# A change to a kernel

A Trainium2 kernel in raw Bass. Each change is traced through the code before it is run; then its result is given, and at the end why.

## The inputs

The reference program's inputs, by name, type and shape:

~~~text
L0_attn_x: float32 [8, 256, 128]
L0_attn_Wz: float32 [128, 128]
L0_attn_bz: float32 [128]
L0_attn_Wh: float32 [128, 128]
L0_attn_bh: float32 [128]
L0_ffn_Wqkv: float32 [6, 128, 3072]
L0_ffn_q_scale: float32 [6, 64]
L0_ffn_k_scale: float32 [6, 64]
L0_ffn_Wo: float32 [6, 1024, 128]
L0_ffn_ln_g: float32 [6, 128]
L0_ffn_ln_b: float32 [6, 128]
L0_ffn_W1: float32 [6, 128, 682]
L0_ffn_b1: float32 [6, 682]
L0_ffn_W2: float32 [6, 341, 128]
L0_ffn_b2: float32 [6, 128]
L1_attn_Wqa: float32 [128, 64]
L1_attn_Wqb: float32 [64, 128]
L1_attn_Wkva: float32 [128, 32]
L1_attn_Wkvb: float32 [32, 64]
L1_attn_Wout: float32 [128, 128]
L1_attn_bout: float32 [128]
L1_ffn_W1: float32 [8, 128, 512]
L1_ffn_b1: float32 [8, 512]
L1_ffn_W2: float32 [8, 512, 128]
L1_ffn_b2: float32 [8, 128]
L1_ffn_Wg: float32 [128, 8]
L1_ffn_bg: float32 [8]
~~~

## The kernel

This version passes the check below. Parts that the changes do not touch are left out, as marked.

~~~python
import math
from contextlib import ExitStack
import numpy as np
import concourse.bass as bass
from concourse import mybir
from concourse.bass import ds
F32 = mybir.dt.float32
BF16 = mybir.dt.bfloat16
I32 = mybir.dt.int32
U32 = mybir.dt.uint32
ALU = mybir.AluOpType
ACT = mybir.ActivationFunctionType
AX = mybir.AxisListType
P = 128
D = 128
NB, SEQ = 8, 256
NT = SEQ // P
DEPTH = 6
HEADS, DH = 16, 64
INNER = HEADS * DH
WIN = 32
NWT = P // WIN
NW = SEQ // WIN
HH = HEADS // 2
HP = HH // 2
UPB = NT * 2
FF = int(D * 4 * 2 / 3)
FC = math.ceil(FF / P)
FSZ = [min(P, FF - P * c) for c in range(FC)]
QH, KVH, QL, KVL, QD = 16, 4, 64, 32, 8
GRP = QH // KVH
NE, DFF = 8, 512
EC = DFF // P
TILES = NB * NT
TG = 4
NGR = TILES // TG
GW = TG * P
EPS = 1e-5
NEG = -1e30
MAGIC = float(0x5F3759DF)
NR_STEPS = 11
WL_STEPS = NR_STEPS + 3
LN_STEPS = NR_STEPS + 4
CONST_COLS = {}
# ... lines 45 to 49 left out
CONST_N = _at
class Signal:
    def __init__(self, sem, per=1, credit=0):
        self.sem, self.per, self.credit = sem, per, credit
    def after(self, n, k=None):
        return (n + self.credit) * self.per + (self.per if k is None else k) if self.per > 1 else n + self.credit + 1
    def start(self, eng):
        if self.credit:
            eng.sem_inc(self.sem, self.credit * self.per)
def steps(eng, count, lag):
    for s in range(lag):
        yield s, (lambda d, s=s: s >= d)
    with eng.Fori(lag, count) as s:
        yield s, (lambda d: True)
    for s in range(count, count + lag):
        yield s, (lambda d, s=s: s - d < count)
def mixed_kernel(nc, A, out):
    with ExitStack() as ctx:
        def sb(name, shape, dt=F32):
            return ctx.enter_context(nc.sbuf_tensor(name, shape, dt))
        def sig(name, per=1, credit=0):
            return Signal(ctx.enter_context(nc.semaphore(name)), per, credit)
        bank = [ctx.enter_context(nc.psum_tensor(f"bank{i}", [P, 512], F32)) for i in range(8)]
        const = sb("const", [P, CONST_N])
        def cst(name):
            a, b = CONST_COLS[name]
            return const[:, a:b]
        ident = cst("ident")
        rot_base = cst("rot").rearrange("p (t k d) -> p t k d", t=NT, k=4)
# ... lines 79 to 83 left out
        xT = sb("xT", [P, NB * SEQ])
        uT = sb("uT", [P, (NB + 1) * SEQ])
        lnin = sb("lnin", [P, SEQ])
        lns = sb("lns", [P, SEQ])
        lnk = sb("lnk", [P, NT, P])
        lnx = sb("lnx", [P, NT, P])
# ... lines 90 to 107 left out
        rnt = sb("rnt", [P, HEADS])
        sc8 = sb("sc8", [P, UPB, HH])
        t1 = sb("t1", [P, 2, HH, DH])
        t2 = sb("t2", [P, 2, HH, DH])
# ... lines 112 to 115 left out
        kBD = sb("kBD", [P, 2, HP, 2, WIN + SEQ])
        vS = sb("vS", [P, UPB, 2, HP, DH])
        vBD = sb("vBD", [P, 2, NW, 2, HP, DH])
        mx = sb("mx", [P, 2, HH])
# ... lines 120 to 141 left out
        ZK = GRP * P // 32
# ... lines 143 to 147 left out
        cp = late[:, 3072:4608].rearrange("p (g k) -> p g k", g=3)
        cpT = [vS[:, i].rearrange("p e q d -> p (e q d)") for i in range(UPB)] + [t1[:, i].rearrange("p h d -> p (h d)") for i in range(2)]
        NTB = len(cpT)
        cos_ = t2[:, :, :, :].rearrange("p m h d -> p m (h d)")
        late = attT[:, :, :].rearrange("p c k -> p (c k)")
        con = late[:, 0:1024].rearrange("p (t k) -> p t k", t=NT)
        zs, za = (t1[:, i].rearrange("p h d -> p (h d)") for i in range(2))
        zb, hs = (t2[:, i].rearrange("p h d -> p (h d)") for i in range(2))
        wst, wmv = sb("wst", [P, TILES, 6]), sb("wmv", [P, TILES, 2])
        wve, wy, wt = sb("wve", [P, TILES]), sb("wy", [P, TILES]), sb("wt", [P, TILES])
        wnorm = attT[:, :, :].rearrange("p c k -> p (c k)").rearrange("p (t d) -> p t d", d=P)
        xn1 = vS[:, :, :, :, :].rearrange("p j e q d -> p (j e q d)")
        wg, bgb, b2e = sb("wg", [P, NE]), sb("bgb", [P, NE]), sb("b2e", [NE, D])
        dlg, dmx = sb("dlg", [P, TILES, NE]), sb("dmx", [P, TILES, 8])
        dix, dixf = sb("dix", [P, TILES, 8], U32), sb("dixf", [P, TILES, 2])
        ddiff, dexp, dden, dp = sb("ddiff", [P, TILES]), sb("dexp", [P, TILES]), sb("dden", [P, TILES]), sb("dp", [P, 2, TILES])
        dw = sb("dw", [P, 2, TILES, NE])
        dwT = xn1[0:NE, :]
        xnA = uT
        wA = sb("wA", [P, NB * NT, NE])
        acc = sb("acc", [P, NB * SEQ])
        late = vBD[:, :, :, :, :, :].rearrange("p h w e q d -> p (h w e q d)")
        w1e = late[:, 0:NE * DFF].rearrange("p (e f) -> p e f", e=NE)
        w2e = late[:, NE * DFF:2 * NE * DFF].rearrange("p (e c d) -> p e c d", e=NE, c=EC)
        eh = wqkv[:, 0:2 * EC * SEQ].rearrange("p (m c k) -> p m c k", m=2, c=EC)
        b1e = sb("b1e", [P, NE * EC])
        xtok = acc[:, :].rearrange("p (t d) -> p t d", d=D)
        ld_const, ld_x, ld_gru = sig("ld_const"), sig("ld_x"), sig("ld_gru")
        held = sig("held")
        ld_exp = sig("ld_exp")
        ld_tail, st_out = sig("ld_tail"), sig("st_out")
        cast_done = sig("cast_done")
        zeroed, zeroed_dve = sig("zeroed"), sig("zeroed_dve")
        x_turned, x_kept = sig("x_turned"), sig("x_kept")
        ln_in = sig("ln_in", credit=1)
        ln_t1 = sig("ln_t1", credit=1)
        ln_tok = sig("ln_tok", credit=1)
        ln_stats = sig("ln_stats", credit=1)
        ln_chain = sig("ln_chain", per=NR_STEPS + 3)
        ln_t2 = sig("ln_t2", credit=1)
        ln_out = sig("ln_out", credit=1)
        w_turn, w_keep, w_norm, w_back, w_out = (sig(x) for x in ("w_turn", "w_keep", "w_norm", "w_back", "w_out"))
        w_chain = sig("w_chain", per=WL_STEPS)
        zh_done, z_sig, gru_a, gru_b, gru_scan, gru_res = (
            sig(x) for x in ("zh_done", "z_sig", "gru_a", "gru_b", "gru_scan", "gru_res"))
        ld_wa = sig("ld_wa")
        tabs = sig("tabs")
        xs_in = sig("xs_in")
        q_mm, k_mm, v_mm = (sig(x, credit=1) for x in ("q_mm", "k_mm", "v_mm"))
        qt_mm, kt_mm, s_mm = (sig(x, credit=4) for x in ("qt_mm", "kt_mm", "s_mm"))
        pt_mm, o_mm, ot_mm = (sig(x, credit=4) for x in ("pt_mm", "o_mm", "ot_mm"))
        y_mm = sig("y_mm", credit=6)
        q_sq, k_sq, v_ev = (sig(x, credit=2) for x in ("q_sq", "k_sq", "v_ev"))
        qt_ev, kt_ev, p_exp, pt_ev, ot_ev = (sig(x, credit=4) for x in ("qt_ev", "kt_ev", "p_exp", "pt_ev", "ot_ev"))
        q_mul, k_mul = sig("q_mul", credit=2), sig("k_mul", credit=2)
        s_max, s_nb, p_sum, p_inv, o_norm = (sig(x, credit=4) for x in ("s_max", "s_nb", "p_sum", "p_inv", "o_norm"))
        ss_red = sig("ss_red", per=2, credit=2)
        nr_chain = sig("nr_chain", per=NR_STEPS, credit=2)
        sc_done = sig("sc_done", credit=2)
        u_res = sig("u_res", credit=6)
        sq_half, q_add, k_add, k_norm = (sig(x, credit=2) for x in ("sq_half", "q_add", "k_add", "k_norm"))
        v_dma = [sig(f"v_dma{j}", per=16 * (10 if j % NT == 0 else 8), credit=1) for j in range(UPB)]
        ld_wf = sig("ld_wf")
        h_mm, f_mm = sig("h_mm", per=FC, credit=2), sig("f_mm", credit=3)
        g_act, h_mul = sig("g_act", per=FC, credit=1), sig("h_mul", per=FC, credit=2)
        f_res = sig("f_res", credit=NB)
        add_u = sig("add_u")
        cswap = sig("cswap")
        lat_mm, lat_ev, c_pq, c_pk, c_pv = (sig(x, credit=2) for x in ("lat_mm", "lat_ev", "c_pq", "c_pk", "c_pv"))
# ... lines 217 to 227 left out
        TAIL_LOADS = 9 + KVH
        credited = {
            "pe": (ln_t1, ln_t2, q_mm, k_mm, v_mm, qt_mm, kt_mm, s_mm, pt_mm, o_mm, ot_mm, y_mm, h_mm, f_mm,
                   lat_mm, c_pq, c_pk, c_pv, c_s, c_pt, c_o, c_z, c_y, e_down),
            "act": (ln_out, ln_tok, q_sq, k_sq, v_ev, qt_ev, kt_ev, p_exp, pt_ev, ot_ev, g_act,
                    cv_ev, lat_ev, c_oev, c_exp, c_ptev, e_gelu),
            "dve": (ln_in, ln_stats, q_mul, k_mul, s_max, s_nb, p_sum, p_inv, o_norm,
                    ss_red, nr_chain, sc_done, u_res, h_mul, f_res,
                    c_mq, c_mk, c_max, c_nb, c_rz, c_nrm, c_res, e_acc),
            "pool": (sq_half, q_add, k_add, k_norm, c_cq, c_ck, c_cv),
            "sp": tuple(v_dma) + tuple(c_back),
        }
        LA_LOADS, LF_LOADS = 8, 10
        LN_F, LN_C = 0, DEPTH * NB
        def hold(eng):
            eng.sem_inc(held.sem, 1)
        def col(t, a):
            return t[:, a:a + 1]
        def wide_turn(pe, w, g, src, bank_):
            for t in range(TG):
                mm = pe.transpose(bank_[:, t * P:(t + 1) * P], src(g * TG + t), ident)
            mm.then_inc(w_turn.sem, 1)
        def wide_stats(dve, tok, g):
            for t in range(g * TG, (g + 1) * TG):
                ins = dve.bn_stats(wst[:, t, :], tok[:, t, :])
            return ins
        def wide_normalise(dve, w, tok):
            dve.wait_ge(w_chain.sem, w_chain.after(w, 1))
# ... lines 256 to 266 left out
        def wide_back(pe, w, g, bank_):
            pe.wait_ge(w_norm.sem, w_norm.after(NGR * w + g))
            for t in range(TG):
                mm = pe.transpose(bank_[:, t * P:(t + 1) * P], wnorm[:, g * TG + t, :], ident)
            mm.then_inc(w_back.sem, 1)
        def wide_out(act, w, g, bank_, dst):
            act.wait_ge(w_back.sem, w_back.after(NGR * w + g))
            act.activation(dst[:, g * GW:(g + 1) * GW], bank_[:, :], ACT.Copy).then_inc(w_out.sem, 1)
        def ln_turn_in(pe, i, src, dst):
            pe.wait_ge(ln_in.sem, ln_in.after(i))
            pe.wait_ge(ln_tok.sem, ln_tok.after(i - 1))
            for t in range(NT):
                mm = pe.transpose(dst[:, t * P:(t + 1) * P], src[:, t * P:(t + 1) * P], ident)
            mm.then_inc(ln_t1.sem, 1)
        def ln_keep(act, i, src):
            act.wait_ge(ln_t1.sem, ln_t1.after(i))
            act.wait_ge(ln_stats.sem, ln_stats.after(i - 1))
            act.activation(lnk[:, :, :].rearrange("p t d -> p (t d)"), src, ACT.Copy).then_inc(ln_tok.sem, 1)
        def ln_turn_out(pe, i, dst):
            pe.wait_ge(ln_stats.sem, ln_stats.after(i))
            pe.wait_ge(ln_out.sem, ln_out.after(i - 1))
            for t in range(NT):
                mm = pe.transpose(dst[:, t * P:(t + 1) * P], lnx[:, t, :], ident)
            mm.then_inc(ln_t2.sem, 1)
        def rsqrt(dve, y, v, tmp, chain, n, first, lo=0, hi=NR_STEPS):
            for k in range(lo, hi):
# ... lines 293 to 299 left out
                    ins = dve.tensor_tensor(tmp, y, y, ALU.mult)
                elif k % 3 == 0:
                    ins = dve.scalar_tensor_tensor(out=tmp, in0=tmp, scalar=-0.5, in1=v, op0=ALU.mult, op1=ALU.mult)
                else:
                    ins = dve.scalar_tensor_tensor(out=y, in0=tmp, scalar=1.5, in1=y, op0=ALU.add, op1=ALU.mult)
                ins.then_inc(chain.sem, 1)
        def ln_normalise(dve, i, lo=0, hi=LN_STEPS):
            for k in range(lo, hi):
                if k == 0:
                    dve.wait_ge(ln_tok.sem, ln_tok.after(i))
                    for t in range(NT):
                        ins = dve.bn_stats(lnst[:, t, :], lnk[:, t, :])
                    ins.then_inc(ln_chain.sem, 1)
                elif k == 1:
                    dve.wait_ge(ln_chain.sem, ln_chain.after(i, 1))
                    hold(dve)
                    for t in range(NT):
                        ins = dve.bn_aggr(lnmv[:, t, :], lnst[:, t, :])
                    ins.then_inc(ln_chain.sem, 1)
                elif k == 2:
                    dve.wait_ge(ln_chain.sem, ln_chain.after(i, 2))
                    dve.tensor_scalar(lnve[:, :], lnmv[:, :, 1], EPS, None, ALU.add).then_inc(ln_chain.sem, 1)
                elif k < 3 + NR_STEPS:
                    rsqrt(dve, lny[:, :], lnve[:, :], lnt[:, :], ln_chain, i, 3, k - 3, k - 2)
                else:
                    dve.wait_ge(ln_chain.sem, ln_chain.after(i))
                    dve.wait_ge(ln_t2.sem, ln_t2.after(i - 1))
                    for t in range(NT):
                        ins = dve.tensor_scalar(lnx[:, t, :], lnk[:, t, :], lnmv[:, t, 0:1], lny[:, t:t + 1],
                                                ALU.subtract, ALU.mult)
                    ins.then_inc(ln_stats.sem, 1)
        def seq_cols(b, n=SEQ, off=0):
            return ds(b * SEQ + off, n) if not isinstance(b, int) else slice(b * SEQ + off, b * SEQ + off + n)
        def shifted_copy(dve, dst, b):
            h = D // 2
            dve.tensor_copy(dst[0:h, :], uT[0:h, seq_cols(b)])
            return dve.tensor_copy(dst[h:D, 1:SEQ], uT[h:D, seq_cols(b, SEQ - 1)])
        L_T, L_S, L_P, L_O = 1, 2, 3, 4
        L_N = UPB + 1
        def units(eng, layer):
            for bs, live in steps(eng, NB, 2):
                B = layer * NB + bs
                n0 = B * UPB
                for j in range(UPB):
                    yield bs, B, j, (lambda d, j=j, live=live: live((d - j + UPB - 1) // UPB)), (lambda d, n0=n0, j=j: n0 + j - d)
        def at_end(bs, j):
            return isinstance(bs, int) and bs == NB + 1 and j == 2
        def attention_pe(pe, layer):
            for bs, B, j, live, unit in units(pe, layer):
                if live(0):
                    n, h, t = unit(0), j // NT, j % NT
                    if j == 0:
                        pe.wait_ge(xs_in.sem, xs_in.after(layer * (NB + 1) + bs))
                    xt = xs[:, t * P:(t + 1) * P]
                    pe.wait_ge(q_sq.sem, q_sq.after(n - 1))
                    pe.matmul(bank[0][:, :], xt, wqkv[:, h * 512:(h + 1) * 512], start=True, stop=True).then_inc(q_mm.sem, 1)
                    pe.wait_ge(k_mul.sem, k_mul.after(n - 1))
                    pe.matmul(bank[1][:, :], xt, wqkv[:, INNER + h * 512:INNER + (h + 1) * 512],
                              start=True, stop=True).then_inc(k_mm.sem, 1)
                if live(L_N + j) and j in (0, 3):
                    i = LN_F + B - 2
                    last = (layer + 1) * NB * UPB - 1
                    pe.wait_ge(v_ev.sem, v_ev.after(unit(1) if live(1) else last))
                    pe.wait_ge(u_res.sem, u_res.after(unit(L_O + 1) if live(L_O + 1) else last))
                    if j == 0:
                        ln_turn_in(pe, i, lns, bank[2][:, 0:SEQ])
                    else:
                        ln_turn_out(pe, i, bank[2][:, 0:SEQ])
                if live(L_P):
                    n = unit(L_P)
# ... lines 370 to 375 left out
                if live(L_O):
                    n = unit(L_O)
                    pe.wait_ge(o_norm.sem, o_norm.after(n))
                    if live(L_S):
                        pe.wait_ge(kt_ev.sem, kt_ev.after(unit(L_S)))
                    else:
                        pe.wait_ge(ot_ev.sem, ot_ev.after(n - 1))
                    for p in range(HP):
# ... lines 384 to 386 left out
                if live(0):
                    n = unit(0)
                    pe.wait_ge(v_ev.sem, v_ev.after(n - 1))
                    pe.wait_ge(u_res.sem, u_res.after(n - L_O - 1))
                    if j == 0:
                        if isinstance(bs, int) and bs == 0:
                            pe.wait_ge(f_res.sem, f_res.after(B - 1))
                    if j in (0, 3) and live(L_N + j):
                        read, i = (ln_tok if j == 0 else ln_out), LN_F + B - 2
                        pe.wait_ge(read.sem, read.after(i))
                    pe.matmul(bank[2][:, :], xt, wqkv[:, 2 * INNER + h * 512:2 * INNER + (h + 1) * 512],
                              start=True, stop=True).then_inc(v_mm.sem, 1)
                if live(L_S):
                    n = unit(L_S)
                    h, t = (j - L_S) % UPB // NT, (j - L_S) % NT
                    pe.wait_ge(qt_ev.sem, qt_ev.after(n))
                    pe.wait_ge(kt_ev.sem, kt_ev.after(n))
# ... lines 404 to 419 left out
                if live(L_P):
                    n = unit(L_P)
                    jj = (j - L_P) % UPB
                    h, t = jj // NT, jj % NT
                    pe.wait_ge(pt_ev.sem, pt_ev.after(n))
                    pe.wait_ge(v_dma[jj].sem, v_dma[jj].after(B if j >= L_P else B - 1))
                    pe.wait_ge(o_norm.sem, o_norm.after(n - 1))
                    for p in range(HP):
# ... lines 428 to 432 left out
                if live(L_T):
                    n, par = unit(L_T), (j - L_T) % 2
                    pe.wait_ge(k_norm.sem, k_norm.after(n))
                    pe.wait_ge(ot_ev.sem, ot_ev.after(n - 3))
                    for p in range(HP):
# ... lines 438 to 440 left out
                if live(L_O):
                    n, jj = unit(L_O), (j - L_O) % UPB
                    h, t = jj // NT, jj % NT
                    pe.wait_ge(ot_ev.sem, ot_ev.after(n))
                    pe.wait_ge(v_ev.sem, v_ev.after(unit(0) if live(0) else n))
                    pe.wait_ge(u_res.sem, u_res.after(n - 1))
                    if j in (0, 3) and live(L_N + j) and not live(0):
                        read, i = (ln_tok if j == 0 else ln_out), LN_F + B - 2
                        pe.wait_ge(read.sem, read.after(i))
                    for c in range(HP):
                        mm = pe.matmul(bank[2][:, 0:P], wo[:, h * HP + c, :], attT[:, h * HP + c, t * P:(t + 1) * P],
                                       start=(c == 0), stop=(c == HP - 1))
                    mm.then_inc(y_mm.sem, 1)
                if at_end(bs, j):
                    pe.wait_ge(ld_wf.sem, (layer + 1) * 16 * LF_LOADS)
                    mlp_up(pe, layer * NB, 0)
        def attention_act(act, layer):
            for bs, B, j, live, unit in units(act, layer):
                if live(0):
                    n = unit(0)
                    act.wait_ge(k_mm.sem, k_mm.after(n))
                    act.wait_ge(sq_half.sem, sq_half.after(n - 1))
                    act.activation(sq[:, HH:, :], bank[1][:, :].rearrange("p (h d) -> p h d", d=DH), ACT.Square).then_inc(k_sq.sem, 1)
                if live(L_N + j) and j == 0:
                    ln_keep(act, LN_F + B - 2, bank[2][:, 0:SEQ])
                if live(L_N + j) and j == 3:
                    act.wait_ge(ln_t2.sem, ln_t2.after(LN_F + B - 2))
                    act.wait_ge(ld_wf.sem, (layer + 1) * 16 * LF_LOADS)
                    act.activation(xnF[:, seq_cols(bs - 2)], bank[2][:, 0:SEQ], ACT.Identity, bias=lngb[:, 1:2],
                                   scale=lngb[:, 0:1]).then_inc(ln_out.sem, 1)
                if live(0):
# ... lines 472 to 482 left out
                if live(L_O):
                    n = unit(L_O)
                    jj = (j - L_O) % UPB
                    h, t = jj // NT, jj % NT
                    act.wait_ge(ot_mm.sem, ot_mm.after(n))
                    act.activation(attT[:, h * HP:(h + 1) * HP, t * P:(t + 1) * P],
                                   bank[4][:, :].rearrange("p (a b) -> p a b", a=HP), ACT.Copy).then_inc(ot_ev.sem, 1)
                if live(L_S):
# ... lines 491 to 494 left out
                    act.wait_ge(p_sum.sem, p_sum.after(n - 2))
                    for hd in range(HH):
                        ins = act.activation(pr[:, par, hd, :], bank[5][:, hd * 64:(hd + 1) * 64], ACT.Exp,
                                             scale=sc8[:, (j - L_S) % UPB, hd:hd + 1], bias=nbias[:, par, hd:hd + 1])
                    ins.then_inc(p_exp.sem, 1)
                if live(L_T):
                    n = unit(L_T)
                    jj = (j - L_T) % UPB
                    h, t = jj // NT, jj % NT
                    act.wait_ge(qt_mm.sem, qt_mm.after(n))
                    act.activation(qT[:, :, :].rearrange("p a b -> p (a b)"), bank[3][:, :], ACT.Copy).then_inc(qt_ev.sem, 1)
                    act.wait_ge(kt_mm.sem, kt_mm.after(n))
                    for e in range(2):
                        ins = act.activation(kBD[64 * e:64 * e + 64, h, :, e, WIN + t * P:WIN + (t + 1) * P],
                                             bank[4][64 * e:64 * e + 64, :].rearrange("p (a b) -> p a b", a=HP), ACT.Copy)
                    ins.then_inc(kt_ev.sem, 1)
                if at_end(bs, j):
                    act.preload_act_table(ACT.Gelu)
                    mlp_gelu(act, layer * NB)
        def attention_dve(dve, layer):
            dve.wait_ge(tabs.sem, layer + 1)
            for bs, B, j, live, unit in units(dve, layer):
                def factors(lag, lo, hi):
                    if live(lag):
                        if lo == 0:
                            n = unit(lag)
                            dve.wait_ge(ss_red.sem, ss_red.after(n, 2))
                            dve.wait_ge(k_norm.sem, k_norm.after(n - 1))
                            dve.wait_ge(sc_done.sem, sc_done.after(n - 1))
                        rsqrt(dve, rn[:, :], ss[:, :], rnt[:, :], nr_chain, unit(lag), 0, lo, hi)
                def norm(at, lo, hi):
                    if j == at and live(L_N + j):
                        ln_normalise(dve, LN_F + B - 2, lo, hi)
                if j == 0 and live(L_N + j):
                    dve.wait_ge(u_res.sem, u_res.after(unit(L_N)))
                    dve.wait_ge(ln_t1.sem, ln_t1.after(LN_F + B - 3))
                    shifted_copy(dve, lns, bs - 2).then_inc(ln_in.sem, 1)
                t = j % NT
                for m, (mm, mul, add) in enumerate(((q_mm, q_mul, q_add), (k_sq, k_mul, k_add))):
                    if live(0):
                        n = unit(0)
                        src = bank[m][:, :].rearrange("p (h d) -> p h d", d=DH)
                        swp = bank[m][:, :].rearrange("p (h s d) -> p h s d", h=HH, s=2)[:, :, ::-1, :]
                        tab = rot[:, t, 2 * m:2 * m + 2, :]
                        dve.wait_ge(mm.sem, mm.after(n))
                        dve.wait_ge(add.sem, add.after(n - 1))
                        dve.tensor_tensor(t1[:, m], src, tab[:, 0, :].unsqueeze(1).broadcast_to([P, HH, DH]), ALU.mult)
                    factors(L_T, 4 + 2 * m, 5 + 2 * m)
                    if live(0):
                        dve.tensor_tensor(t2[:, m].rearrange("p h (s d) -> p h s d", s=2), swp,
                                          tab[:, 1, :].rearrange("p (s d) -> p s d", s=2).unsqueeze(1).broadcast_to([P, HH, 2, DH // 2]),
                                          ALU.mult).then_inc(mul.sem, 1)
                    factors(L_T, 5 + 2 * m, 6 + 2 * m)
                if live(L_P):
                    n, par = unit(L_P), (j - L_P) % 2
                    dve.wait_ge(p_exp.sem, p_exp.after(n))
                    dve.tensor_reduce(psm[:, par, :], pr[:, par], AX.X, ALU.add).then_inc(p_sum.sem, 1)
                norm(1, 5, 6)
                norm(2, 10, 11)
                factors(L_T, 8, 9)
                if live(L_P):
                    dve.wait_ge(p_sum.sem, p_sum.after(n))
                    dve.wait_ge(o_norm.sem, o_norm.after(n - 2))
                    dve.reciprocal(rinv[:, par, :], psm[:, par, :]).then_inc(p_inv.sem, 1)
                norm(1, 6, 7)
                norm(2, 11, 12)
                factors(L_T, 9, NR_STEPS)
                if live(L_S):
                    n, par = unit(L_S), (j - L_S) % 2
                    dve.wait_ge(s_mm.sem, s_mm.after(n))
                    dve.tensor_reduce(mx[:, par, :], bank[5][:, :].rearrange("p (h k) -> p h k", h=HH), AX.X, ALU.max).then_inc(s_max.sem, 1)
                if live(L_S):
# ... lines 567 to 569 left out
                    dve.scalar_tensor_tensor(out=nbias[:, par, :], in0=mx[:, par, :], scalar=-1.0,
                                             in1=sc8[:, (j - L_S) % UPB, :], op0=ALU.mult, op1=ALU.mult).then_inc(s_nb.sem, 1)
                norm(1, 7, 8)
                norm(2, 12, 13)
                if live(L_T):
                    n, jj = unit(L_T), (j - L_T) % UPB
                    dve.wait_ge(nr_chain.sem, nr_chain.after(n))
                    dve.wait_ge(p_exp.sem, p_exp.after(n - UPB))
                    dve.tensor_scalar(sc8[:, jj, :], rn[:, 0:HH], 8.0, None, ALU.mult).then_inc(sc_done.sem, 1)
                norm(1, 8, 9)
# ... lines 580 to 585 left out
                norm(0, 0, 1)
                if j == UPB - 1 and live(0):
                    dve.wait_ge(v_mm.sem, v_mm.after(unit(0)))
                    shifted_copy(dve, xs, bs + 1).then_inc(xs_in.sem, 1)
                if live(0):
                    dve.wait_ge(ss_red.sem, ss_red.after(n, 1))
                    dve.tensor_scalar(ss[:, :], ss[:, :], 1e-24, None, ALU.max).then_inc(ss_red.sem, 1)
                norm(0, 1, 2)
                norm(1, 9, 10)
                norm(2, 14, LN_STEPS)
                if live(L_P):
                    n, par = unit(L_P), (j - L_P) % 2
                    dve.wait_ge(o_mm.sem, o_mm.after(n))
                    dve.wait_ge(p_inv.sem, p_inv.after(n))
                    dve.wait_ge(ot_mm.sem, ot_mm.after(n - 2))
                    dve.tensor_tensor(ob[:, par], bank[7][:, :].rearrange("p (h d) -> p h d", h=HH),
                                      rinv[:, par, :].unsqueeze(2).broadcast_to([P, HH, DH]), ALU.mult).then_inc(o_norm.sem, 1)
                norm(0, 2, 3)
                for k in range(4):
                    factors(0, k, k + 1)
                    if k < 2:
                        norm(0, 3 + k, 4 + k)
                if live(L_O):
                    n = unit(L_O)
                    u = uT[:, seq_cols(bs if j >= L_O else bs - 1, P, (j - L_O) % NT * P)]
                    dve.wait_ge(y_mm.sem, y_mm.after(n))
                    dve.wait_ge(u_res.sem, u_res.after(n - NT))
                    dve.tensor_tensor(u, u, bank[2][:, 0:P], ALU.add).then_inc(u_res.sem, 1)
                if at_end(bs, j):
                    dve.wait_ge(ld_wf.sem, (layer + 1) * 16 * LF_LOADS)
                    for c in range(FC):
                        mlp_gate(dve, layer * NB, 0, c)
        def attention_pool(pool, layer):
            pool.wait_ge(ld_wa.sem, (layer + 1) * 16 * LA_LOADS)
            pool.wait_ge(k_mul.sem, k_mul.after(layer * NB * UPB - 1))
            for t in range(NT):
                ins = pool.tensor_tensor(rot[:, t], rot_base[:, t], qks[:, :, :], ALU.mult)
            ins.then_inc(tabs.sem, 1)
            for bs, B, j, live, unit in units(pool, layer):
                if live(0):
                    n, par = unit(0), j % 2
                    pool.wait_ge(q_mul.sem, q_mul.after(n))
                    pool.wait_ge(qt_mm.sem, qt_mm.after(n - 2))
                    pool.tensor_tensor(qr[:, par, :].rearrange("p (h d) -> p h d", h=HH), t1[:, 0], t2[:, 0], ALU.add).then_inc(q_add.sem, 1)
                    pool.wait_ge(k_sq.sem, k_sq.after(n))
                    pool.wait_ge(q_sq.sem, q_sq.after(n))
                    pool.wait_ge(ss_red.sem, ss_red.after(n - 1, 1))
                    pool.tensor_tensor(sqh[:, :, :], sq[:, :, 0:DH // 2], sq[:, :, DH // 2:], ALU.add).then_inc(sq_half.sem, 1)
                if live(L_T):
                    n, par = unit(L_T), (j - L_T) % 2
                    pool.wait_ge(k_add.sem, k_add.after(n))
                    pool.wait_ge(nr_chain.sem, nr_chain.after(n))
                    pool.wait_ge(kt_mm.sem, kt_mm.after(n - 2))
                    pool.tensor_tensor(kr[:, par], kr0[:, :, :], rn[:, HH:].unsqueeze(2).broadcast_to([P, HH, DH]),
                                       ALU.mult).then_inc(k_norm.sem, 1)
                if live(0):
                    n = unit(0)
                    pool.wait_ge(k_mul.sem, k_mul.after(n))
                    pool.wait_ge(k_norm.sem, k_norm.after(n - 1))
                    pool.tensor_tensor(kr0[:, :, :], t1[:, 1], t2[:, 1], ALU.add).then_inc(k_add.sem, 1)
        def value_moves(h, t, j):
            for e in range(2):
                base = 64 * e
                for w in range(t * NWT, (t + 1) * NWT + 1):
                    lo = w * WIN - WIN
                    a, b = max(lo, t * P), min(lo + 2 * WIN, (t + 1) * P)
                    if w < NW and a < b:
                        yield (vBD[base + a - lo:base + b - lo, h, w, e, :, :], vS[a - t * P:b - t * P, j, e, :, :])
        def attention_sp(sp, layer):
            with sp.Fori(0, NB) as b:
                B = layer * NB + b
                for j in range(UPB):
                    n = B * UPB + j
                    sp.wait_ge(v_ev.sem, v_ev.after(n))
                    hold(sp)
                    sp.wait_ge(o_mm.sem, o_mm.after(n - 3))
                    for dst, src in value_moves(j // NT, j % NT, j):
                        sp.dma_start(dst, src).then_inc(v_dma[j].sem, 16)
        def gated_cols(s, c):
            if isinstance(s, int):
                return hT[0:FSZ[c], s % 2, c, :]
            return hT[0:FSZ[c], ds(s % 2, 1), c, :].rearrange("p m k -> p (m k)")
        def is_first(s):
            return isinstance(s, int) and s == 0
        def mlp_up(pe, B, s):
            pe.wait_ge(ln_out.sem, ln_out.after(LN_F + B))
            for c in range(FC):
                pe.wait_ge(h_mul.sem, h_mul.after(B - 1, c + 1))
                for m in range(2):
                    o = m * FF + c * P
                    mm = pe.matmul(bank[3 + c][0:FSZ[c], m * SEQ:(m + 1) * SEQ], w1[:, o:o + FSZ[c]], xnF[:, seq_cols(s)],
                                   start=True, stop=True)
                mm.then_inc(h_mm.sem, 1)
        def mlp_gelu(act, B):
            for c in range(FC):
                act.wait_ge(h_mm.sem, h_mm.after(B, c + 1))
                act.wait_ge(h_mul.sem, h_mul.after(B - 1, c + 1))
                act.activation(gs[0:FSZ[c], c, :], bank[3 + c][0:FSZ[c], SEQ:2 * SEQ], ACT.Gelu,
                               bias=b1c[0:FSZ[c], 1, c:c + 1]).then_inc(g_act.sem, 1)
        def mlp_gate(dve, B, s, c):
            dve.wait_ge(g_act.sem, g_act.after(B, c + 1))
            dve.wait_ge(f_mm.sem, f_mm.after(B - 2))
            dve.scalar_tensor_tensor(out=gated_cols(s, c), in0=bank[3 + c][0:FSZ[c], 0:SEQ],
                                     scalar=b1c[0:FSZ[c], 0, c:c + 1], in1=gs[0:FSZ[c], c, :],
                                     op0=ALU.add, op1=ALU.mult).then_inc(h_mul.sem, 1)
        def mlp_pe(pe, layer):
            pe.wait_ge(u_res.sem, u_res.after((layer + 1) * NB * UPB - 1))
            hold(pe)
            for s, live in steps(pe, NB, 1):
                B = layer * NB + s
                if live(0) and not is_first(s):
                    mlp_up(pe, B, s)
                if live(1):
                    pe.wait_ge(h_mul.sem, h_mul.after(B - 1))
                    pe.wait_ge(f_res.sem, f_res.after(B - 2))
                    pe.wait_ge(ln_out.sem, ln_out.after(LN_F + (layer + 1) * NB - 1))
                    for c in range(FC):
                        mm = pe.matmul(bank[2][:, 0:SEQ], w2[0:FSZ[c], c, :], gated_cols(s - 1, c), start=(c == 0), stop=(c == FC - 1))
                    mm.then_inc(f_mm.sem, 1)
        def mlp_act(act, layer):
            with act.Fori(1, NB) as s:
                mlp_gelu(act, layer * NB + s)
        def mlp_dve(dve, layer):
            for s, live in steps(dve, NB, 1):
                B = layer * NB + s
                for c in range(FC):
                    if live(0) and not is_first(s):
                        mlp_gate(dve, B, s, c)
                if live(1):
                    b = s - 1
                    if not live(0):
                        dve.wait_ge(f_res.sem, f_res.after(layer * NB))
                        shifted_copy(dve, xs, 0).then_inc(xs_in.sem, 1)
                    dve.wait_ge(f_mm.sem, f_mm.after(B - 1))
                    dve.scalar_tensor_tensor(out=uT[:, seq_cols(b)], in0=bank[2][:, 0:SEQ], scalar=b2c[:, 0:1],
                                             in1=uT[:, seq_cols(b)], op0=ALU.add, op1=ALU.add).then_inc(f_res.sem, 1)
        def load_layer(sp, layer):
            def row(name):
                return A[name][ds(layer, 1)]
            half = DH // 2
            sp.wait_ge(y_mm.sem, y_mm.after(layer * NB * UPB - 1))
            hold(sp)
            for m, name in ((0, "L0_ffn_q_scale"), (2, "L0_ffn_k_scale")):
                v = row(name)
# ... lines 730 to 734 left out
            sp.wait_ge(f_res.sem, f_res.after(layer * NB - 1))
            hold(sp)
            full = (FC - 1) * P
            sp.dma_start(w1[:, :], row("L0_ffn_W1").rearrange("l p n -> (l p) n")).then_inc(ld_wf.sem, 16)
# ... lines 739 to 749 left out
        def tail_loads(sp):
            def load(dst, src, **how):
                sp.dma_start(dst, src, **how).then_inc(ld_tail.sem, 16)
            load(wqa[:, :], A["L1_attn_Wqa"])
            load(wqb[:, 0, :], A["L1_attn_Wqb"])
# ... lines 755 to 765 left out
        def swap_weights(dve):
            dve.wait_ge(ld_tail.sem, 16 * TAIL_LOADS)
            dve.tensor_copy(wvb[:, :].rearrange("k (r d) -> k r d", r=KVH), wkvn[:, :, :, 1])
            dve.tensor_copy(wkb[:, 0, :].rearrange("k (r j d) -> k r j d", r=KVH, j=GRP),
                            wkvn[:, :, :, 0].unsqueeze(2).broadcast_to([KVL, KVH, GRP, QD])).then_inc(cswap.sem, 1)
            dve.wait_ge(cswap.sem, 1)
            for w in (wqb, wkb):
                ins = dve.tensor_copy(w[:, 1, :].rearrange("k (c s) -> k c s", s=2),
                                      w[:, 0, :].rearrange("k (c s) -> k c s", s=2)[:, :, ::-1])
            ins.then_inc(cswap.sem, 1)
        def xcols(t):
            return xT[:, t * P:(t + 1) * P]
        def gru_pe(pe):
            pe.wait_ge(ld_const.sem, 16)
# ... lines 780 to 788 left out
            def gates(g):
                pe.wait_ge(w_out.sem, w_out.after(g))
                if g >= 2:
                    pe.wait_ge(gru_b.sem, gru_b.after(g - 2))
                for m in range(2):
                    mm = pe.matmul(bank[2 * (g % 2) + m][:, :], wzh[:, m, :], xn1[:, g * GW:(g + 1) * GW], start=True, stop=True)
                mm.then_inc(zh_done.sem, 1)
            def turn(g):
                pe.wait_ge(gru_res.sem, gru_res.after(g))
                wide_turn(pe, 1, g, xcols, bank[4 + g])
# ... lines 799 to 806 left out
        def gru_act(act):
# ... lines 808 to 811 left out
            def keep(g):
                act.wait_ge(w_turn.sem, w_turn.after(g))
                act.activation(xtok[:, g * TG:(g + 1) * TG, :].rearrange("p t d -> p (t d)"), bank[4 + g][:, :],
                               ACT.Copy).then_inc(w_keep.sem, 1)
# ... lines 816 to 824 left out
            for g in range(NGR):
                wide_out(act, 1, g, bank[g], uT)
        def gru_dve(dve):
            dve.wait_ge(ld_x.sem, 16)
# ... lines 829 to 855 left out
            def stats(g):
                dve.wait_ge(w_keep.sem, w_keep.after(g))
                return wide_stats(dve, xtok, g)
            for g in range(NGR):
                scan(g)
# ... lines 861 to 867 left out
            dve.wait_ge(w_out.sem, w_out.after(2 * NGR - 1))
            shifted_copy(dve, xs, 0).then_inc(xs_in.sem, 1)
        GROUPS = ([(0, r, 0, GRP, 1) for r in range(KVH)] + [(1, r, j, 2, 2) for j in (0, 2) for r in range(KVH)])
        NG = len(GROUPS)
        G_T = 2
        O_SLOT = KVH + 2
        obank = (bank[4], bank[1])
        def lagged(g, lag, live):
            k = g - lag
            return (live(1), 1, k) if k >= 0 else (live(2), 2, k + NG)
        def lat_pe(pe):
            pe.wait_ge(ld_tail.sem, 16 * TAIL_LOADS)
# ... lines 880 to 883 left out
            for s, live in steps(pe, NB, 2):
                for g in range(NG):
# ... lines 886 to 902 left out
                    if ok:
                        G = NG * (s - lag) + k
# ... lines 905 to 909 left out
                    for n in range(3):
                        first = O_SLOT + KVH * n
                        c, ok = (s - 1, live(1)) if first < NG else (s - 2, live(2))
                        if g == first % NG and ok:
                            if n == 0:
                                pe.wait_ge(c_cv.sem, c_cv.after(c))
# ... lines 916 to 925 left out
                    for t, slot in ((0, 0), (1, 8)):
                        c = s - 2
                        if g == slot and live(2):
                            pe.wait_ge(c_back[t].sem, c_back[t].after(c))
                            if t == 0:
                                pe.wait_ge(c_res.sem, c_res.after(c - 1))
                            else:
                                pe.wait_ge(c_nrm.sem, c_nrm.after(2 * c))
                                if live(1):
                                    pe.wait_ge(cv_ev.sem, cv_ev.after(s - 1))
                            pe.matmul(bank[2][:, :], zsel, cos_[:, t, :], start=True, stop=True).then_inc(c_z.sem, 1)
                    if g == 10 and live(2):
                        c = s - 2
                        pe.wait_ge(c_nrm.sem, c_nrm.after(2 * c + 1))
# ... lines 940 to 942 left out
                        mm.then_inc(c_y.sem, 1)
                    if g == 3 and live(1):
                        b = s - 1
                        if live(2):
# ... lines 947 to 970 left out
        def lat_act(act):
            act.preload_act_table(ACT.Exp)
            for s, live in steps(act, NB, 2):
                for g in range(NG):
                    ok, lag, k = lagged(g, G_T, live)
                    if ok:
                        G = NG * (s - lag) + k
# ... lines 978 to 981 left out
                    if live(1):
                        G = NG * (s - 1) + g
# ... lines 984 to 991 left out
                    for t, slot in ((0, 7), (1, 3)):
                        c, ok = (s - 1, live(1)) if t == 0 else (s - 2, live(2))
                        if g == slot and ok:
                            act.wait_ge(c_o.sem, c_o.after(3 * c + 2 * t))
                            act.wait_ge(c_nrm.sem, c_nrm.after(2 * (c - 1) + t))
                            act.activation(cos_[:, t, :], obank[t][:, :], ACT.Copy).then_inc(c_oev.sem, 1)
                    if live(0):
# ... lines 999 to 1004 left out
                        if g == 7:
# ... lines 1006 to 1009 left out
                            act.activation(ckva[:, :], bank[0][0:KVL, SEQ:2 * SEQ], ACT.Copy).then_inc(lat_ev.sem, 1)
                    if live(1) and g == 3:
                        b = s - 1
                        act.wait_ge(c_pv.sem, c_pv.after(b))
# ... lines 1014 to 1016 left out
        def lat_dve(dve):
            dve.wait_ge(f_res.sem, f_res.after(DEPTH * NB - 1))
            dve.tensor_tensor(xT[:, :], xT[:, :], uT[:, 0:NB * SEQ], ALU.add).then_inc(add_u.sem, 1)
            dve.wait_ge(add_u.sem, 1)
            dve.wait_ge(ld_tail.sem, 16 * TAIL_LOADS)
            for s, live in steps(dve, NB, 2):
                for g in range(NG):
                    if live(0) and g == 0:
                        dve.wait_ge(ln_t1.sem, ln_t1.after(LN_C + s - 1))
                        dve.tensor_copy(lnin[:, :], xT[:, seq_cols(s)]).then_inc(ln_in.sem, 1)
                    i = LN_C + s
                    norm = live(0) and 1 <= g <= 5
                    if live(1):
                        G = NG * (s - 1) + g
# ... lines 1031 to 1055 left out
                    if g == 11 and live(2):
                        c = s - 2
                        dve.wait_ge(c_y.sem, c_y.after(c))
                        dve.scalar_tensor_tensor(out=xT[:, seq_cols(c)], in0=bank[2][:, 0:SEQ], scalar=boutc[:, 0:1],
                                                 in1=xT[:, seq_cols(c)], op0=ALU.add, op1=ALU.add).then_inc(c_res.sem, 1)
                    if live(0):
                        if g == 8:
# ... lines 1063 to 1072 left out
                def mask_keys(j, k0, k1):
                    pool.tensor_tensor(ckm[:, j:j + 2, k0:k1], ck[:, k0:k1].unsqueeze(1).broadcast_to([P, 2, k1 - k0]),
                                       cst("rowmask")[:, j:j + 2].unsqueeze(2).broadcast_to([P, 2, k1 - k0]),
                                       ALU.mult).then_inc(c_ckm.sem, 1)
# ... lines 1077 to 1087 left out
            def values(s):
                pool.wait_ge(cv_ev.sem, cv_ev.after(s))
                hold(pool)
                pool.wait_ge(c_o.sem, c_o.after(3 * s - 1))
                hold(pool)
                pool.tensor_copy(cvp[:, :, :, 0:QD], cvn[:, :, :, :]).then_inc(c_cv.sem, 1)
# ... lines 1094 to 1099 left out
            def rows(t, r):
                return cos_[32 * r + QD:32 * r + QD + 1, t, :]
            def spread(t, r, m):
                return crs[32 * r:32 * r + 32, t, m, :]
# ... lines 1104 to 1138 left out
        def gate_act(act):
            for g in range(NGR):
                act.wait_ge(w_turn.sem, w_turn.after(NGR + g))
                act.activation(acc[:, g * GW:(g + 1) * GW], bank[g][:, :], ACT.Copy).then_inc(w_keep.sem, 1)
            for g in range(NGR):
                wide_out(act, 2, g, bank[4 + g], xnA)
            act.wait_ge(d_ch.sem, 3)
            act.activation(dexp[:, :], ddiff[:, :], ACT.Exp).then_inc(d_e.sem, 1)
            for g in range(NGR):
                act.wait_ge(d_wT.sem, d_wT.after(g))
                act.activation(dwT[:, g * GW:(g + 1) * GW], bank[4 + g][0:NE, :], ACT.Copy).then_inc(d_wTev.sem, 1)
        GATE_STEPS = 11
        def gate_dve(dve):
# ... lines 1152 to 1158 left out
            def link(ins):
                nonlocal k
                k += 1
                ins.then_inc(d_ch.sem, 1)
                dve.wait_ge(d_ch.sem, k)
            def by_expert(v):
                return v.unsqueeze(2).broadcast_to([P, TILES, NE])
# ... lines 1166 to 1188 left out
            for g in range(NGR):
                a = acc[:, g * GW:(g + 1) * GW]
                dve.wait_ge(d_b2.sem, d_b2.after(g))
                dve.tensor_tensor(a, a, bank[g][:, :], ALU.add).then_inc(d_acc.sem, 1)
        def expert_slots(eng):
            for s, live in steps(eng, NB, 1):
                for e in range(NE):
                    yield s, e, live(0), (live(0) if e else live(1)), NE * s + e
# ... lines 1197 to 1217 left out
        def experts_act(act):
            act.preload_act_table(ACT.Gelu)
            for s, e, first, second, n in expert_slots(act):
                if first:
                    act.wait_ge(e_down.sem, e_down.after(n - 2))
                    for hb in range(2):
                        act.wait_ge(e_up.sem, e_up.after(2 * n + hb))
                        for c in range(2):
                            ch = 2 * hb + c
                            ins = act.activation(eh[:, e % 2, ch, :], bank[2 * (e % 2) + hb][:, c * SEQ:(c + 1) * SEQ], ACT.Gelu,
                                                 bias=b1e[:, e * EC + ch:e * EC + ch + 1])
                        ins.then_inc(e_gelu.sem, 1)
# ... lines 1230 to 1248 left out
        def _(sp):
# ... lines 1250 to 1258 left out
            with sp.Fori(0, DEPTH) as layer:
                load_layer(sp, layer)
                attention_sp(sp, layer)
            sp.wait_ge(y_mm.sem, y_mm.after(DEPTH * NB * UPB - 1))
            sp.dma_start(w1e, A["L1_ffn_W1"].rearrange("e p f -> p e f")).then_inc(ld_exp.sem, 16)
            sp.dma_start(w2e, A["L1_ffn_W2"].rearrange("e (c p) d -> p e c d", p=P)).then_inc(ld_exp.sem, 16)
            lat_sp(sp)
            with sp.Fori(0, NB) as b:
                sp.wait_ge(e_acc.sem, e_acc.after(NE * b + NE - 1))
                hold(sp)
                sp.dma_start(out[ds(b, 1)].rearrange("b (t p) d -> p (b t) d", p=P),
                             acc[:, seq_cols(b)].rearrange("p (t d) -> p t d", t=NT)).then_inc(st_out.sem, 16)
            sp.wait_ge(st_out.sem, 16 * NB)
        @block.gpsimd
# ... lines 1273 to 1286 left out
        def _(act):
            for x in credited["act"]:
                x.start(act)
            gru_act(act)
            act.wait_ge(zeroed_dve.sem, 1)
            with act.Fori(0, DEPTH) as layer:
                act.preload_act_table(ACT.Exp)
                attention_act(act, layer)
                mlp_act(act, layer)
            lat_act(act)
            gate_act(act)
            experts_act(act)
# ... lines 1299 to 1332 left out
def constants():
    c = np.zeros((P, CONST_N), np.float32)
    def put(name, v):
        a, b = CONST_COLS[name]
        c[:v.shape[0], a:b] = v.reshape(v.shape[0], b - a)
# ... lines 1338 to 1360 left out
    put("iota", np.tile(np.arange(NE, dtype=f32), (P, 1)))
# ... lines 1362 to 1364 left out
    put("band", np.tile(np.concatenate([band, edge], 0), (1, HH)).astype(f32))
# ... lines 1366 to 1371 left out
    put("causal", np.stack([np.tile(tri, (1, 4)), np.tile(np.concatenate([0.0 * tri, tri], 1), (1, 2))], 1).astype(f32))
    return c
_INS = ['L0_attn_x', 'L0_attn_Wz', 'L0_attn_bz', 'L0_attn_Wh', 'L0_attn_bh', 'L0_ffn_Wqkv', 'L0_ffn_q_scale',
# ... lines 1375 to 1377 left out
def kernel(**inputs):
# ... lines 1379 to 1383 left out
    A = {}
    for name, a in arrays.items():
        A[name] = nc.dram_tensor(f"in_{name}_dram", a.shape, mybir.dt.from_np(a.dtype), kind="ExternalInput").ap()
    out = nc.dram_tensor("out_0_dram", (NB, SEQ, D), F32, kind="ExternalOutput").ap()
# ... lines 1388 to 1391 left out
~~~

## The check

Each version is built for the chip and then run in the instruction-level simulator with its race detector on. The run must end, and the outputs must be finite and agree with the reference within bounds. A version can fail by a data race, a semaphore race, a deadlock, NaN or inf, wrong values, a read of memory that it has not written, or a refusal by the build. The simulator fills memory that was never written with NaN and refuses most reads of bytes that still belong to an earlier tile. The race detector takes semaphore waits and drains, with what follows from them, as order. Queue order serves between TensorE's matmuls and transposes, except in the row-tile case below; on another engine it does not order a compute instruction's write after an earlier compute instruction's read, whatever the distance. It also counts as data races, when nothing orders them, two engines on one PSUM bank and 32-partition quadrant, reads included; two matmuls from different row tiles of one tiling mode into one bank and quadrant; and two Pool instructions in which different Q7 cores both read or both write the same 16 partitions, the cores being counted from each operand's start partition. A wait on an engine's compute instruction covers its earlier compute instructions. Most reads of SBUF or PSUM bytes last written under another tensor's name are refused, padding included.

## Change 1, to the kernel above

~~~diff
--- before.py
+++ after.py
@@ -180,6 +180,7 @@
         zeroed, zeroed_dve = sig("zeroed"), sig("zeroed_dve")
         x_turned, x_kept = sig("x_turned"), sig("x_kept")
         ln_in = sig("ln_in", credit=1)
+        lns_low = sig("lns_low")
         ln_t1 = sig("ln_t1", credit=1)
         ln_tok = sig("ln_tok", credit=1)
         ln_stats = sig("ln_stats", credit=1)
@@ -330,10 +331,10 @@
                     ins.then_inc(ln_stats.sem, 1)
         def seq_cols(b, n=SEQ, off=0):
             return ds(b * SEQ + off, n) if not isinstance(b, int) else slice(b * SEQ + off, b * SEQ + off + n)
-        def shifted_copy(dve, dst, b):
+        def shifted_copy(eng, dst, b):
             h = D // 2
-            dve.tensor_copy(dst[0:h, :], uT[0:h, seq_cols(b)])
-            return dve.tensor_copy(dst[h:D, 1:SEQ], uT[h:D, seq_cols(b, SEQ - 1)])
+            eng.tensor_copy(dst[0:h, :], uT[0:h, seq_cols(b)])
+            return eng.tensor_copy(dst[h:D, 1:SEQ], uT[h:D, seq_cols(b, SEQ - 1)])
         L_T, L_S, L_P, L_O = 1, 2, 3, 4
         L_N = UPB + 1
         def units(eng, layer):
@@ -525,10 +526,6 @@
                 def norm(at, lo, hi):
                     if j == at and live(L_N + j):
                         ln_normalise(dve, LN_F + B - 2, lo, hi)
-                if j == 0 and live(L_N + j):
-                    dve.wait_ge(u_res.sem, u_res.after(unit(L_N)))
-                    dve.wait_ge(ln_t1.sem, ln_t1.after(LN_F + B - 3))
-                    shifted_copy(dve, lns, bs - 2).then_inc(ln_in.sem, 1)
                 t = j % NT
                 for m, (mm, mul, add) in enumerate(((q_mm, q_mul, q_add), (k_sq, k_mul, k_add))):
                     if live(0):
@@ -622,6 +619,19 @@
                 ins = pool.tensor_tensor(rot[:, t], rot_base[:, t], qks[:, :, :], ALU.mult)
             ins.then_inc(tabs.sem, 1)
             for bs, B, j, live, unit in units(pool, layer):
+                if j == 0 and live(L_N + j):
+                    h = D // 2
+                    pool.wait_ge(u_res.sem, u_res.after(unit(L_N)))
+                    pool.wait_ge(ln_t1.sem, ln_t1.after(LN_F + B - 3))
+                    last = unit(1) if live(1) else (layer + 1) * NB * UPB - 1
+                    pool.wait_ge(k_add.sem, k_add.after(last))
+                    pool.wait_ge(k_norm.sem, k_norm.after(unit(2) if live(1) else last))
+                    hold(pool)
+                    pool.tensor_copy(lns[0:h, :], uT[0:h, seq_cols(bs - 2)]).then_inc(lns_low.sem, 1)
+                    pool.wait_ge(lns_low.sem, lns_low.after(LN_F + B - 2))
+                    hold(pool)
+                    pool.tensor_copy(lns[h:D, 1:SEQ], uT[h:D, seq_cols(bs - 2, SEQ - 1)]).then_inc(ln_in.sem, 1)
+                    pool.wait_ge(ln_in.sem, ln_in.after(LN_F + B - 2))
                 if live(0):
                     n, par = unit(0), j % 2
                     pool.wait_ge(q_mul.sem, q_mul.after(n))
~~~

### Trace

**Step 1. The hunks.**
- Hunk 1 adds semaphore `lns_low` (per 1, credit 0).
- Hunk 2 renames `shifted_copy`'s parameter to `eng`; its two copies are unchanged.
- Hunk 3 removes from `attention_dve`, at j=0, the waits on `u_res` and `ln_t1` and the copy into `lns` that incremented `ln_in`.
- Hunk 4 adds to `attention_pool`, at j=0, four waits, a copy into `lns[0:64]` (+`lns_low`), a wait on it, a copy into `lns[64:128, 1:256]` (+`ln_in`), and a wait on `ln_in`.

**Step 2. Indices.** UPB=4, L_N=5. At j=0 `live(L_N)` is `live((5-0+3)//4)` = `live(2)`. `steps(eng, NB, 2)` gives bs=0,1 (not live), the loop 2..7, then 8 and 9. The block runs 8 times per layer, with i = 8·layer+bs-2, so 0..47 over six layers. `lns_low.after(i)` = i+1 and `ln_in.after(i)` = i+2 including the credit, which match one increment each per trip. `seq_cols(bs - 2)` covers batches 0..7, and the upper half reads 255 columns into 255. The shapes agree.

**Step 3. Does Pool read a finished uT?** `u_res.after(unit(L_N))` has unit n0-5 = 4(B-2)+3, the last unit of batch bs-2. DVE increments `u_res` after each update, and a wait covers DVE's earlier ones. All four units of the batch are therefore in. The read-after-write closes on that wait.

**Step 4. Can uT be overwritten under Pool's read?** The next writer of those columns is `mlp_dve`, behind `f_mm`. PE issues that matmul after `ln_out.after(LN_F + (layer + 1) * NB - 1)`. The chain back is ACT's `ln_t2`, PE's `ln_stats`, DVE's `ln_tok`, ACT's `ln_t1`, and PE's `ln_in` in `ln_turn_in`. Pool's second copy raises `ln_in`, and Pool had waited on `lns_low` before it. Both reads are ordered before the write.

**Step 5. lns itself.** PE's transposes of trip i-1 read `lns`, and Pool's first write waits `ln_t1.after(LN_F + B - 3)`. For i=0 this is value 1, PE's credit. PE's next read waits `ln_in.after(i)`, which orders both copies. Column 0 of rows 64..127 is still not written by the copy; its initial fill lies in left-out lines. If DVE filled it, Pool's wait on `u_res` carries it to PE; if Pool did, the wait on `ln_in` covers it.

**Step 6. Do Q7 cores clash?** Counted from the start partition, the second copy puts core 0 on partitions 64..79, where a 128-partition instruction uses core 4. The Trainium skill's GPSIMD page says that consecutive Pool instructions are no barrier between cores. Every earlier full-width Pool instruction must therefore be finished.
- Middle trip, bs=4: the last Pool instructions are `q_add`, `sq_half` of n0-1, `k_norm` of n0-2 and `k_add` of n0-1. The wait on `k_add.after(unit(1))` names the last and covers the rest.
- bs=8: `live(1)` holds (7<8), so the units are again n0-1 and n0-2.
- bs=9: `live(1)` fails. The last arithmetic instruction was `k_norm` of the layer's final unit, at bs=8, j=0; `last` = 32(layer+1)-1 names it. The bs=8 copies had been waited on.

Between the copies stands the `lns_low` wait. After them, `ln_in.after(LN_F + B - 2)` stands before `q_add`, or before the next layer's `rot` products. No pair is left open.

**Step 7. Deadlock?** Trip bs, j=0: Pool needs `u_res` of n0-5, which DVE makes at the end of (bs-1, j=3) from PE's `y_mm` there. Those slots need Pool's `k_norm` only to n0-2 and `k_add` to n0-1, both already issued by Pool. `k_norm(n0-2)` needs `nr_chain(n0-2)`, which DVE ends in (bs-1, j=3) before its `u_res`. PE at (bs, j=0) issues the q and k matmuls, then stops on `ln_in`; nothing Pool awaits lies past that. `ln_t1` of trip i-1 was issued at (bs-1, j=0). DVE at j=0 starts with `q_mm(n0)` and `q_add(n0-1)`, both available. In the drain at bs=9, `u_res` of the layer's last unit comes from bs=8, j=3. No cycle.

**Step 8. What did DVE lose?** The `ln_t1` wait guarded only `lns`. The self-wait on `u_res` also drained DVE's earlier reads at j=0, and queue order does not order a DVE write after a DVE read. Is a reuse now bare?
- `lnst`, `lnmv`: step 0 waits `ln_tok(i)`, and ACT's `ln_keep` waited `ln_stats(i-1)`, covering the last readers.
- `psm`: the `p_inv.after(n)` wait before `o_norm` covers the reciprocal that read it.
- `rinv`: `o_norm.after(n - 2)`.
- `t1`, `t2`: the reader is Pool, waited through `add.after(n - 1)`.
- `u`: `u_res.after(n - NT)` and `y_mm`.
- `xs` reads of uT: `xs_in` to PE and back by `y_mm`.
- `mx`, `ss`: some guards sit in left-out lines. The removed block ran only at j=0 with bs≥2, while the same reuse occurs at j=1..3 and at bs=1, so those guards have to stand without it.

None is shown to be bare.

**Step 9. ln_in has two incrementing engines now.** DVE gives the credit and the tail's increments; Pool gives the 48 between. The credit precedes DVE's first `u_res`, which Pool awaits, so it comes before Pool's first. In `lat_dve` the first increment follows `ln_t1.after(LN_C - 1)`, and PE raised that only after Pool's 48th. The value sequence is fixed: credit 1, Pool 2..49, DVE from 50. Pool's last wait, for 49, can be met only by Pool's own increment. DVE's 50 is not visibly ordered after that wait being passed, but it cannot stand in for the 49th. No ambiguous wait is found, though this is the place most exposed to a strict detector.

**Step 10. Legality.** Pool copies fp32 SBUF to SBUF, both operands starting at the same partition (0 or 64), with no PSUM operand. One semaphore more is small, though the full total cannot be formed. `hold` only increments `held`, which no printed line waits on.

**Step 11. Weighing.** No fault follows from the printed lines. The riskiest new access is the 64-start Pool copy, whose clash with full-width Pool work is closed by `pool.wait_ge(k_add.sem, ...)`, `k_norm` in the drain, and the closing `ln_in` wait. The split incrementing of `ln_in` is the remaining risk. The forecast is a pass.

Verdict before the run: it passes the check (chance of passing: 82 in 100).

### Result

The version passed the check.

## Why change 1 passed

A near version failed with a data race:

~~~text
RaceCondition: Serialization hazard (Pool instruction with Q7 core 4 reading SBUF partitions 64-79 then Pool instruction with Q7 core 0 reading SBUF partitions 64-79): the earlier instruction is Pool instruction #44 and engine Pool is only synchronized with Pool instructions through #43 when the current instruction issues; two Q7 cores both reading, or both writing, the same 16 SBUF partitions at the same time can corrupt data and hang the Pool engine (seen on trn2 hardware). Make the Pool engine wait for the earlier instruction's completion before it issues the current one.
Earlier instruction:
[cut]
~~~

From that version to this one:

~~~diff
--- before.py
+++ after.py
@@ -181,4 +181,5 @@
         x_turned, x_kept = sig("x_turned"), sig("x_kept")
         ln_in = sig("ln_in", credit=1)
+        lns_low = sig("lns_low")
         ln_t1 = sig("ln_t1", credit=1)
         ln_tok = sig("ln_tok", credit=1)
@@ -620,9 +621,16 @@
             for bs, B, j, live, unit in units(pool, layer):
                 if j == 0 and live(L_N + j):
+                    h = D // 2
                     pool.wait_ge(u_res.sem, u_res.after(unit(L_N)))
+                    pool.wait_ge(ln_t1.sem, ln_t1.after(LN_F + B - 3))
+                    last = unit(1) if live(1) else (layer + 1) * NB * UPB - 1
+                    pool.wait_ge(k_add.sem, k_add.after(last))
+                    pool.wait_ge(k_norm.sem, k_norm.after(unit(2) if live(1) else last))
                     hold(pool)
-                    pool.wait_ge(ln_t1.sem, ln_t1.after(LN_F + B - 3))
+                    pool.tensor_copy(lns[0:h, :], uT[0:h, seq_cols(bs - 2)]).then_inc(lns_low.sem, 1)
+                    pool.wait_ge(lns_low.sem, lns_low.after(LN_F + B - 2))
                     hold(pool)
-                    shifted_copy(pool, lns, bs - 2).then_inc(ln_in.sem, 1)
+                    pool.tensor_copy(lns[h:D, 1:SEQ], uT[h:D, seq_cols(bs - 2, SEQ - 1)]).then_inc(ln_in.sem, 1)
+                    pool.wait_ge(ln_in.sem, ln_in.after(LN_F + B - 2))
                 if live(0):
                     n, par = unit(0), j % 2
~~~

The likeliest break is the Pool copy that starts at partition 64. The rule, from the check and the message, counts Q7 cores from each operand's start partition, so core 0 reads 64-79 there, while a Pool instruction over all 128 partitions reads them with core 4.

The near version issued `shifted_copy(pool, lns, bs - 2)` with no Pool completion wait in front. Its message has core 4 reading 64-79 in #44, then core 0 reading them, with Pool synchronized only through #43. The lower copy uses cores 0 to 3, so #44 is a full-width instruction. It is likely `k_add` of unit n0-1, Pool's last before that block; the message's text is cut.

Here `pool.wait_ge(k_add.sem, k_add.after(last))` with the `k_norm` wait covers that instruction. `pool.wait_ge(lns_low.sem, ...)`, directly before the upper copy, covers it again, since a wait on an engine's compute instruction covers its earlier compute instructions. By that reading either would do; not run separately. The closing `ln_in` wait separates the upper copy from the next full-width instruction; a run without it is not run.

On a chip. No chip run of this version is shown, and a pass in the simulator leaves that open.

The trace in hindsight. Step 6 decided it: it found the core clash and the waits around the 64-start copy. It credits the entry to `k_add` and `k_norm`; the `lns_low` wait also closes it. Two details in step 7 are off. "`k_add` to n0-1": the printed DVE wait in that slot is `add.after(n - 1)` with n = n0-1, so n0-2. "`ln_t1` of trip i-1 was issued at (bs-1, j=0)" fails for bs=2, where it comes from the preceding layer's bs=9, or for i=0 from the credit. Neither makes a cycle. Step 6's list of what follows the copies is short: at bs=8 `live(0)` fails, so the next Pool instruction is `k_norm` of the layer's final unit, and the closing `ln_in` wait stands before it too. The pass settles, for the checker, the doubts over `ln_in`'s two incrementing engines (step 9), the fill of `lns` column 0 (step 5), and step 8's reuses. Steps 5 and 8 rested partly on left-out lines.

To carry over. When a copy that starts at partition 64 moves to Pool among full-width Pool instructions, count the Q7 cores from each operand's start and check for a Pool completion wait both before and after it.
